# A change to a kernel

A Trainium2 kernel in raw Bass. Each change is traced through the code before it is run; then its result is given, and at the end why.

## The inputs

From the reference program:

~~~python
kernel_name = 'mk_prb_d2_jaxref_r8_4517a7'
~~~

The reference program's inputs, by name, type and shape:

~~~text
L0_attn_h: float32 [16, 256, 128]
L0_attn_Wqvk: float32 [128, 384]
L0_attn_Wo: float32 [128, 128]
L0_ffn_router_w: float32 [8, 128]
L0_ffn_router_b: float32 [8]
L0_ffn_W: float32 [8, 128, 256]
L0_ffn_V: float32 [8, 128, 256]
L0_ffn_W_out: float32 [8, 256, 128]
L1_attn_Wq: float32 [8, 16, 16]
L1_attn_Wk: float32 [8, 16, 16]
L1_attn_Wv: float32 [8, 16, 16]
L1_attn_W1: float32 [128, 128]
L1_attn_W2: float32 [128, 128]
L1_attn_gn_w: float32 [128]
L1_attn_gn_b: float32 [128]
L1_ffn_Wr: float32 [128, 8]
L1_ffn_br: float32 [8]
L1_ffn_W1: float32 [8, 128, 512]
L1_ffn_b1: float32 [8, 512]
L1_ffn_W2: float32 [8, 512, 128]
L1_ffn_b2: float32 [8, 128]
~~~

## The kernel

This version passes the check below. Parts that the changes do not touch are left out, as marked.

~~~python
from contextlib import ExitStack
import concourse.bass as bass
from concourse import mybir
F32 = mybir.dt.float32
F32R = mybir.dt.float32r
BF16 = mybir.dt.bfloat16
U32 = mybir.dt.uint32
ALU = mybir.AluOpType
ACT = mybir.ActivationFunctionType
AX = mybir.AxisListType
ds = bass.ds
P = 128
B, S, D = 16, 256, 128
N = B * S
NT = N // P
TB = S // P
EPS = 1e-5
H0, HD0 = 16, 8
H1, HD1 = 8, 16
E = 8
FH0 = 256
CAP = 256
# ... lines 23 to 29 stand in the diff
TOP_P = 0.8
NEG = -1e30
# ... lines 32 to 40 stand in the diff
BLK = 512
NB = N // BLK
TPB = BLK // P
ARRIVE = (0, 2, 4, 10, B)
# ... lines 45 to 47 left out
def build(nc, a, out):
    ctx = ExitStack()
    with ctx:
        def sb(name, shape, dt=F32, where=ctx):
            return where.enter_context(nc.sbuf_tensor(name, shape, dt))
        def sem(name):
            return ctx.enter_context(nc.semaphore(name))
# ... lines 55 to 63 left out
        ident_h = sb("ident_h", [P, P], BF16)
        mask_qk = sb("mask_qk", [P, P], BF16)
        mask_kq = sb("mask_kq", [P, P], BF16)
        before = sb("before", [P, P], BF16)
# ... lines 68 to 81 left out
        eps = sb("eps", [P, 1])
# ... lines 83 to 89 stand in the diff
        v_all = sb("v_all", [P, NT, H0 + 1, HD0], where=era)
        logits0 = sb("logits0", [P, NT, E], where=era)
# ... lines 92 to 94 left out
        rb0 = sb("rb0", [P, E], where=era)
        w_o = sb("w_o", [P, D], where=era)
        zero = sb("zero", [P, 512], where=era)
        places = sb("places", [P, P + 2 * NT + 1], where=era)
# ... lines 99 to 106 left out
        ones_t = sb("ones_t", [P, NT], where=era)
# ... lines 108 to 113 stand in the diff
        y_sb = xg
# ... lines 115 to 121 left out
        m8 = sb("m8", [P, 2, GH, TB], where=era)
        m_neg = sb("m_neg", [2 * GH, 4, P], BF16, where=era)
        q_st = sb("q_st", [P, PAIRS, 2 * GH, S], BF16, where=era)
        k_st = sb("k_st", [P, PAIRS, 2 * GH, S], BF16, where=era)
# ... lines 126 to 133 left out
        with ExitStack() as part:
            stats1 = sb("stats1", [P, NT, 6], where=part)
# ... lines 136 to 143 stand in the diff
        gT = sb("gT", [P, 2 * P], where=era)
# ... lines 145 to 182 left out
        ps = ctx.enter_context(nc.psum_tensor("ps", [P, 8, 512], F32))
# ... lines 184 to 199 left out
        v_put = sem("v_put")
# ... lines 201 to 208 stand in the diff
        v_here = sem("v_here")
        rden_done = sem("rden_done")
        wvn_done, wo_mm, at_put, x_attn, x1_done = (sem(n) for n in ("wvn_done", "wo_mm", "at_put", "x_attn", "x1_done"))
        out_done = sem("out_done")
        rows_marked, tiles_marked, tiles_known, slots_mm = (sem(n) for n in ("rows_marked", "tiles_marked", "tiles_known", "slots_mm"))
        expert_rows, xgt_mm, xgt_put = (sem(n) for n in ("expert_rows", "xgt_mm", "xgt_put"))
# ... lines 215 to 221 stand in the diff
        qk1_mm, qk1_scaled, qk1_hi, qk1_res, qk1_mid, qk1_lo = (
# ... lines 223 to 241 left out
        def num(g): return g[0] * RING + g[1]
        def div(g, by): return g[0] * (RING // by) + g[1] // by
# ... lines 244 to 262 stand in the diff
            return not known(g) or num(g) >= n
# ... lines 264 to 267 left out
        def within(g, total):
            return not known(g) or num(g) < total
# ... lines 270 to 272 left out
        def known_block(j): return j if isinstance(j, int) else None
# ... lines 274 to 280 left out
        def run_sequences(eng, step, peel=0):
# ... lines 282 to 302 left out
        TAIL0 = 4
        TAIL1 = 7
        SUMS = 5
        PARTS = 8
# ... lines 307 to 310 left out
        def ps_s(c): return ps[:, c, :]
        def ps_st(c): return ps[:, 3 + c, :]
        def ahead_of_all(g): return known(g) and num(g) == 1
        ps_o = ps[:, 6, 0:S]
# ... lines 315 to 321 stand in the diff
        def _(sp):
            for c, part_in in enumerate(x_in):
                tiles = slice(ARRIVE[c] * TB, ARRIVE[c + 1] * TB)
                sp.dma_start(x[:, tiles, :], a["h"][:, tiles, :]).then_inc(part_in, 16)
# ... lines 326 to 378 left out
            def clear(c):
                rows = y_tok.rearrange("(p r) d -> p (r d)", p=P).rearrange("p (c n k) -> p c n k", c=CLEARS, k=512)
                sp.dma_start(rows[:, c], zero[:, :].unsqueeze(1).broadcast_to([P, 2 * N * D // P // CLEARS // 512, 512])).then_inc(cleared, 16)
            def bring_experts(k, brought):
                sp.wait_ge(y_out, SLOTS // P * 16)
# ... lines 384 to 390 stand in the diff
                    load_expert(0, num(g) - 2)
                    load_expert(1, num(g) - 2)
                if known(g) and num(g) == E + 2:
# ... lines 394 to 409 stand in the diff
            def load_first(e):
                sp.dma_start(w1_first[:, :], a["w1_first"][:, ds(e, 1), :].rearrange("p o f -> p (o f)")).then_inc(first_in, 16)
# ... lines 412 to 444 left out
            for b in range(B - 4, B):
                keep_parts1(b, b % 4)
                for n, after in ((2, B - 4), (3, B - 1)):
                    if b == after:
                        sp.wait_ge(qk1_stored[n], 32)
# ... lines 450 to 456 stand in the diff
                    load_sequence(div(far, 2), at(far, RING) // 2, stack1_in[at(far, RING) // 2])
# ... lines 458 to 501 left out
        def _(pool):
# ... lines 503 to 523 left out
            def put_values(b, u):
                for t in range(TB):
                    last = nc.gpsimd.tensor_copy(v_ring[:, u, t, :, 0:HD0],
                                                 v_all[:, ds(b * TB + t, 1), 0:H0, :].rearrange("p o h d -> p (o h) d"))
                last.then_inc(v_here, 1)
# ... lines 529 to 540 stand in the diff
                                            in_offset=bass.IndirectOffsetOnAxis(ap=tok_in[:, c:c + 1], axis=0)).then_inc(expert_rows, 16)
            def give_back(e):
                pool.wait_ge(y_put, e + 1)
# ... lines 544 to 563 stand in the diff
# ... lines 564 to 617 left out
            def add_expert(j, e):
                pool.wait_ge(yv, j * E + e + 1)
                if e:
                    if e > 1:
                        pool.wait_ge(summed, j * (E - 1) + e - 1)
                    nc.gpsimd.tensor_tensor(acc[:, :], acc[:, :], yt[:, e % 2, :], ALU.add).then_inc(summed, 1)
# ... lines 624 to 633 left out
        def _(act):
# ... lines 635 to 668 left out
            def negate_max(g):
                act.wait_ge(mtr_done, num(g) + 1)
                if past(g, 4):
                    act.wait_ge(mrow_in[at(g, 4)], div(g, 4) * 16)
                nc.scalar.activation(m_neg[:, at(g, 4), :], ps_m, ACT.Copy, scale=-1.0).then_inc(mneg_done, 1)
            def evacuate(g):
# ... lines 675 to 677 left out
                nc.scalar.activation(o_ring[:, at(g, 2), :], ps_o, ACT.Copy).then_inc(o_evac, 1)
            def put_heads0(b, u):
                act.wait_ge(wv_mm, b + 1)
                if not isinstance(b, int) or b >= 2:
                    act.wait_ge(wo_mm, b - 1)
                nc.scalar.activation(wvn[:, u, :], ps_wv, ACT.Copy).then_inc(wvn_done, 1)
            wait_kept(act, 1)
# ... lines 685 to 704 stand in the diff
                for c in range(SLOTS // 512):
                    act.wait_ge(xgt_mm, c + 1)
                    nc.scalar.activation(xgT[:, c * 512:(c + 1) * 512], ps[:, c, :], ACT.Copy).then_inc(xgt_put, 1)
# ... lines 708 to 715 left out
# ... lines 716 to 724 stand in the diff
# ... lines 725 to 784 left out
            def evacuate1(g):
                act.wait_ge(pv1_done, num(g) + 1)
                if past(g, 2):
                    act.wait_ge(turned1, num(g) - 1)
# ... lines 789 to 795 stand in the diff
                b = due(g, 5)
                if b is not None:
# ... lines 798 to 841 left out
        def _(dve):
# ... lines 843 to 899 left out
            def then(instruction):
                step[0] += 1
                instruction.then_inc(routed, 1)
                dve.wait_ge(routed, step[0])
# ... lines 904 to 910 stand in the diff
                    then(nc.vector.scalar_tensor_tensor(out=left, in0=picked[:, 0, :, :], scalar=-3e38, in1=logits0[:, :, :],
                                                        op0=ALU.mult, op1=ALU.add))
                best = r_s[:, 2 + c, 0, :]
                then(nc.vector.tensor_reduce(best, left, AX.X, ALU.max))
                then(nc.vector.tensor_tensor(r_a[:, 0, :, :], left, best.unsqueeze(2).broadcast_to(by_expert), ALU.is_equal))
            def pick_first(c):
                then(nc.vector.tensor_tensor(r_a[:, 1, :, :], r_a[:, 0, :, :], rank_e[:, 1, :].unsqueeze(1).broadcast_to(by_expert), ALU.mult))
                then(nc.vector.tensor_reduce(r_s[:, 4, 0, :], r_a[:, 1, :, :], AX.X, ALU.max))
                last = nc.vector.tensor_tensor(picked[:, c, :, :], r_a[:, 1, :, :], r_s[:, 4, 0, :].unsqueeze(2).broadcast_to(by_expert), ALU.is_equal)
                then(last)
                if c:
                    nc.vector.tensor_tensor(chosen[:, :, :], picked[:, 0, :, :], picked[:, 1, :, :], ALU.add).then_inc(counted, 1)
                    nc.vector.tensor_tensor(r_s[:, 0, 0, :], r_s[:, 3, 0, :], r_s[:, 2, 0, :], ALU.subtract).then_inc(pick_d, 1)
# ... lines 924 to 929 left out
            place, expert, row, tile_of, second = (r_s[:, k, :, :] for k in (3, 4, 5, 6, 7))
# ... lines 931 to 942 left out
            def index_in():
                nc.vector.tensor_reduce(place, r_a[:, :, :, :], AX.X, ALU.add)
                then(nc.vector.tensor_reduce(expert, r_b[:, :, :, :], AX.X, ALU.add))
# ... lines 946 to 951 stand in the diff
                some = slice(n * 2 * NT // MARKS, (n + 1) * 2 * NT // MARKS)
                shape = [P, 2 * NT // MARKS, P]
                nc.vector.tensor_tensor(of_row[:, some, :], row.rearrange("p c t -> p (c t)")[:, some].unsqueeze(2).broadcast_to(shape),
                                        places[:, 0:P].unsqueeze(1).broadcast_to(shape), ALU.is_equal).then_inc(rows_marked, 1)
            def index_out():
                dve.wait_ge(slots_mm, 1)
                whole, empty, beyond, less = (tok[:, k, :] for k in range(4))
                then(nc.vector.tensor_copy(less, ps_slots[:, ST:2 * ST]))
                then(nc.vector.scalar_tensor_tensor(out=whole, in0=less, scalar=float(P), in1=ps_slots[:, 0:ST], op0=ALU.mult, op1=ALU.add))
                nc.vector.tensor_scalar(empty, whole, 0.5, NOWHERE, ALU.is_lt, ALU.mult)
# ... lines 962 to 973 stand in the diff
                then(nc.vector.scalar_tensor_tensor(out=w_v, in0=rb1_s[:, 0:H1].unsqueeze(2).broadcast_to([P, H1, HD1]), scalar=-1.0 / HD1,
                                                    in1=w_v, op0=ALU.mult, op1=ALU.add))
            def split_layer1(parts, src):
                hi, lo = parts
                then(nc.vector.tensor_copy(r32(hi[:, :]), src))
                nc.vector.tensor_tensor(r32(lo[:, :]), src, hi[:, :], ALU.subtract).then_inc(consts_ready, 1)
            def row_max(g):
# ... lines 981 to 1046 stand in the diff
                dve.wait_ge(o_turned, num(g) + 1)
                if k == 0 and past(g, 8):
                    dve.wait_ge(wv_mm, div(g, GPB0) - 1)
                heads = ps_tok.rearrange("p (t h r) -> p t h r", t=TB, h=GH)
                nc.vector.reciprocal(rden[:, at(g, 2), :, :], heads[:, :, :, HD0]).then_inc(inverted, 1)
                dve.wait_ge(inverted, num(g) + 1)
                nc.vector.tensor_tensor(wv_tok[:, u, :, k * GH * HD0:(k + 1) * GH * HD0].rearrange("p t (h d) -> p t h d", h=GH),
# ... lines 1054 to 1082 stand in the diff
                        dve.wait_ge(gated, e)
                    nc.vector.tensor_tensor(act_t[:, :, :].rearrange("p c t -> p (c t)"), ps[:, 2 + e % 2, :],
                                            act_s[:, :, :].rearrange("p c t -> p (c t)"), ALU.mult).then_inc(gate_s, 1)
# ... lines 1086 to 1088 left out
                    nc.vector.tensor_tensor(act_g[:, e % 2, :, :].rearrange("p c t -> p (c t)"), ps[:, e % 2, :],
                                            act_t[:, :, :].rearrange("p c t -> p (c t)"), ALU.mult).then_inc(gated, 1)
                    if e == 2:
                        centre_values()
                    if e == 3:
# ... lines 1094 to 1100 stand in the diff
                dve.wait_ge(rstd_ready, 2 * B + 2 * n - 1)
                nc.vector.scalar_tensor_tensor(out=shift[:, tiles], in0=moments[:, tiles, 0], scalar=-1.0, in1=rstd[:, tiles],
                                               op0=ALU.mult, op1=ALU.mult).then_inc(rstd_ready, 1)
# ... lines 1104 to 1129 left out
                    shift_of(2, LATE)
# ... lines 1131 to 1137 stand in the diff
                    if past(g, 2):
                        dve.wait_ge(pv1_done, num(g) - 1)
                    nc.vector.tensor_tensor(sc[:, u, 0:2, :].rearrange("p c (h t) -> p (c h) t", h=GH),
                                            ps[:, 3 * u:3 * u + 2, :].rearrange("p c (h t) -> p (c h) t", h=GH),
                                            upto[:, :].unsqueeze(1).broadcast_to([P, 2 * GH, P]), ALU.mult).then_inc(masked, 1)
# ... lines 1143 to 1257 left out
        def _(pe):
# ... lines 1259 to 1280 left out
            pe.wait_ge(consts_ready, 5)
# ... lines 1282 to 1303 stand in the diff
                last.then_inc(s_done, 1)
            def turn_max(g):
# ... lines 1306 to 1317 stand in the diff
                qs, ks = (st[0:R0 + 1, r // 2, (r % 2) * GH:(r % 2) * GH + GH, :] for st in (q_st, k_st))
                if past(g, 1):
# ... lines 1320 to 1341 stand in the diff
                    pe.wait_ge(o_evac, num(g))
                    pe.wait_ge(wv_put, num(g))
                for h in range(GH):
# ... lines 1345 to 1350 stand in the diff
                                            start=False, stop=True, skip_group_check=True)
# ... lines 1352 to 1393 stand in the diff
                last.then_inc(slots_mm, 1)
            def turn_out(g):
                pe.wait_ge(o_evac, num(g) + 1)
                for t in range(TB):
                    last = nc.tensor.transpose(ps_tok[:, t * P:(t + 1) * P], o_ring[:, at(g, 2), t * P:(t + 1) * P], ident[:, :])
                last.then_inc(o_turned, 1)
# ... lines 1400 to 1411 left out
            def middle():
# ... lines 1413 to 1440 left out
                for e in range(E):
                    if e + 1 < E:
# ... lines 1443 to 1449 stand in the diff
                pe.wait_ge(xl_put, b + 1)
# ... lines 1451 to 1522 left out
            def hidden(j, m):
# ... lines 1524 to 1530 left out
                if known_block(j) != 0 or m >= 4:
# ... lines 1532 to 1538 stand in the diff
# ... lines 1539 to 1623 left out
    at = np.arange(P)
# ... lines 1625 to 1668 left out
~~~

## The check

Each version is built for the chip and then run in the instruction-level simulator with its race detector on. The run must end, and the outputs must be finite and agree with the reference within bounds. A version can fail by a data race, a semaphore race, a deadlock, NaN or inf, wrong values, a read of memory that it has not written, or a refusal by the build. The simulator fills memory that was never written with NaN and refuses most reads of bytes that still belong to an earlier tile. The race detector takes semaphore waits and drains, with what follows from them, as order. Queue order serves between TensorE's matmuls and transposes, except in the row-tile case below; on another engine it does not order a compute instruction's write after an earlier compute instruction's read, whatever the distance. It also counts as data races, when nothing orders them, two engines on one PSUM bank and 32-partition quadrant, reads included; two matmuls from different row tiles of one tiling mode into one bank and quadrant; and two Pool instructions in which different Q7 cores both read or both write the same 16 partitions, the cores being counted from each operand's start partition. A wait on an engine's compute instruction covers its earlier compute instructions. Most reads of SBUF or PSUM bytes last written under another tensor's name are refused, padding included.

## Change 1, to the kernel above

~~~diff
--- before.py
+++ after.py
@@ -23,7 +23,7 @@
 SLOTS = E * CAP
 ST = SLOTS // P
 NOWHERE = 2e6
-MARKS = 8
+MARKS = 16
 CLEARS = 8
 FH1 = 512
 FC = FH1 // P
@@ -32,9 +32,15 @@
 GH = 4
 G0 = B * H0 // GH
 G1 = B * H1 // GH
-MIDDLE = 3
+MIDDLE = 4
 GPB0 = H0 // GH
 RING = 8
+COUNT = 4
+MARK = 10
+FIND = 20
+COLLECTS = 24
+GIVES = MIDDLE * RING
+BRING = GIVES + RING
 PAIRS = RING // 2
 R0 = 9 * HD0
 R1 = 8 * HD1
@@ -83,7 +89,6 @@
         warm = sb("warm", [P, 1])
         rb1_s = sb("rb1_s", [P, H1])
         gates = sb("gates", [P, NT, E])
-        pick_p = sb("pick_p", [P, 2, NT])
         era = ExitStack()
         w1_raw = sb("w1_raw", [P, 2 * P + PROJ1], where=era)
         y_top = sb("y_top", [P, NT, D], where=era)
@@ -108,6 +113,10 @@
         tok_in = sb("tok_in", [P, ST], U32, where=era)
         tok_out = sb("tok_out", [P, ST], U32, where=era)
         tok = sb("tok", [P, 4, ST], where=era)
+        pick_p = sb("pick_p", [P, 2, NT], where=era)
+        r_rest = sb("r_rest", [P, 2 * NT], where=era)
+        p_parts = sb("p_parts", [P, 3, 2 * NT], BF16, where=era)
+        p_slot = sb("p_slot", [P, ST], where=era)
         y_more = sb("y_more", [P, NT, D], where=era)
         xg = y_more[:, 0:ST, :]
         xgT = y_more[:, ST:NT, :].rearrange("p t c -> p (t c)")
@@ -136,8 +145,8 @@
             o_ring = sb("o_ring", [P, 2, S], where=part)
             probs = sb("probs", [P, 2, 3, 512], where=part)
             in_tile = sb("in_tile", [P, 2 * NT, ST], BF16, where=part)
-            of_tile = sb("of_tile", [P, 2 * NT, 2, ST], BF16, where=part)
-            of_row = sb("of_row", [P, 2 * NT, P], BF16, where=part)
+            of_tile = sb("of_tile", [P, 2 * NT, 5, ST], BF16, where=part)
+            of_row = y_top.rearrange("p t d -> p (t d)").bitcast(BF16).rearrange("p (n r) -> p n r", r=P)
         era.close()
         era = ExitStack()
         x_hl = sb("x_hl", [P, 2, N], where=era)
@@ -201,8 +210,10 @@
         ones_row = sem("ones_row")
         qk_stored = [sem(f"qk_stored{v}") for v in range(4)]
         stack_in = [sem(f"stack_in{r}") for r in range(PAIRS)]
+        early_done, early_max = sem("early_done"), sem("early_max")
         s_done, max_done, mtr_done, mneg_done = sem("s_done"), sem("max_done"), sem("mtr_done"), sem("mneg_done")
         mrow_in = [sem(f"mrow_in{r}") for r in range(4)]
+        early_cut, late_cut = sem("early_cut"), sem("late_cut")
         st_done, exp_done, pv_done, o_evac = sem("st_done"), sem("exp_done"), sem("pv_done"), sem("o_evac")
         o_turned, wv_put, wv_mm = sem("o_turned"), sem("wv_put"), sem("wv_mm")
         inverted = sem("inverted")
@@ -215,7 +226,7 @@
         up_mm, sig_done, gate_s, gated, down_mm, y_put = (sem(n) for n in ("up_mm", "sig_done", "gate_s", "gated", "down_mm", "y_put"))
         routed, counted, indexed, pick_d, pick_e = (sem(n) for n in ("routed", "counted", "indexed", "pick_d", "pick_e"))
         gathered = [sem(f"gathered{u}") for u in range(2)]
-        cleared, y_out, last_rows = sem("cleared"), sem("y_out"), sem("last_rows")
+        cleared, y_out = sem("cleared"), sem("y_out")
         x1_half = sem("x1_half")
         xh_put, xl_put = sem("xh_put"), sem("xl_put")
         p1_mm = sem("p1_mm")
@@ -244,19 +255,27 @@
         def plus(g, k): return g[0], g[1] + k
         def at(g, size): return g[1] % size
         def known(g): return isinstance(g[0], int)
-        def run_slots(eng, total, slot, middle=None, peel=1, tail=0):
-            for n in range(peel * RING):
+        def run_groups(slot, middle=None, tail=0):
+            for n in range(G0 + tail):
+                if n == MIDDLE * RING and middle is not None:
+                    middle()
                 slot((0, n))
-            last = total // RING - 1
-            stretches = [(peel, last)] if middle is None else [(peel, MIDDLE), (MIDDLE, MIDDLE + 1), (MIDDLE + 1, last)]
-            for k, (first, end) in enumerate(stretches):
-                if k == 1:
-                    middle()
-                with eng.Fori(first, end) as i:
-                    for r in range(RING):
-                        slot((i, r), late=k == 2)
+        def run_slots(eng, total, slot, tail=0):
+            for n in range(RING):
+                slot((0, n))
+            with eng.Fori(1, total // RING - 1) as i:
+                for r in range(RING):
+                    slot((i, r))
             for n in range(total - RING, total + tail):
-                slot((0, n), late=True)
+                slot((0, n))
+        def pair_added(b):
+            return BRING + 2 + b + (2 if b >= 12 else 0)
+        def pair_counted(b):
+            return BRING + 4 + b if b < 12 else 4 * b + 10 - 2 * (b > 12) if b < B - 1 else 4 * b + 7
+        def by_table(g):
+            return known(g) and COLLECTS <= num(g) < GIVES + RING
+        def cut(g):
+            return num(g) + 1 - (0 if known(g) and num(g) < COLLECTS else GIVES + RING - COLLECTS)
         def half_ring(g, after):
             return (g[1] - after) // 2 % 2
         def past(g, n):
@@ -315,7 +334,7 @@
         ps_tok = ps[:, 6, S:2 * S]
         ps_wv = ps[:, 7, P:P + S]
         ps_m = ps[0:2 * GH, 7, 0:P]
-        ps_slots = ps[:, 7, P + S:P + S + 2 * ST]
+        ps_slots = ps[:, 7, P + S:P + S + 5 * ST]
         def ps_count(n): return ps[:, 6 + n, S:2 * S]
         qk_rows = qk_parts.rearrange("b c i (d a h) t -> b c (i d) a (h t)", d=HD0, a=2)
         @block.sync
@@ -384,7 +403,7 @@
                 for c, y in enumerate((y_top, y_more)):
                     sp.dma_start(y[:, ds(k * (NT // 8), NT // 8), :],
                                  y_tok[ds(k * (N // 8) + c * N, N // 8)].rearrange("(t p) d -> p t d", p=P)).then_inc(brought, 16)
-            def slot(g, late=False):
+            def slot(g):
                 if within(plus(g, 2), G0):
                     move_max(plus(g, 2))
                 if known(g) and 0 <= num(g) - 2 < E:
@@ -394,16 +413,17 @@
                     sp.wait_ge(zeroed, 5)
                 if known(g) and 0 <= num(g) - E - 2 < CLEARS:
                     clear(num(g) - E - 2)
-                if late and not known(g) and g[1] % GPB0 == 0:
-                    bring_experts(div(plus(g, -(MIDDLE + 1) * RING), GPB0), gathered[g[1] // GPB0 % 2])
-                if known(g) and num(g) in (G0 - RING, G0 - RING + 2):
-                    bring_experts((num(g) - (G0 - RING)) // 2 + 6, last_rows)
+                if 0 <= num(g) - BRING < 16 and num(g) % 2 == 0:
+                    k = (num(g) - BRING) // 2
+                    if k >= 2:
+                        sp.wait_ge(x1_half, 4 * (k - 1))
+                    bring_experts(k, gathered[k % 2])
                 if g[1] % 2 == 1 and within(plus(g, 7), G0):
                     far = plus(g, 7)
                     sp.wait_ge(st_done, num(g) + 1)
                     load_pair(div(far, GPB0), at(far, GPB0) // 2, at(far, RING) // 2)
-            run_slots(sp, G0, slot, lambda: None, peel=2)
-            sp.wait_ge(x1_done, 2)
+            run_groups(slot)
+            sp.wait_ge(x1_done, 8)
             sp.dma_start(gam[:, :, :], a["gam"]).then_inc(late_in, 16)
             def load_raw(name, e, u):
                 sp.dma_start(w_raw[:, u, :], a[name][:, ds(e, 1), :].rearrange("p o f -> p (o f)")).then_inc(raw_in[u], 16)
@@ -450,7 +470,7 @@
                         load_sequence(n, n, stack1_in[n])
             for v in range(4):
                 sp.wait_ge(qk1_stored[v], 16 * (B // 4 + 1))
-            def slot(g, late=False):
+            def slot(g):
                 if g[1] % 2 == 1 and within(plus(g, 7), G1):
                     far = plus(g, 7)
                     sp.wait_ge(s1_done, num(g) + 1)
@@ -529,12 +549,21 @@
             pool.wait_ge(v_put, B + CREDIT)
             for u in range(2):
                 put_values(u, u)
-            def mark_tiles():
+            def mark_tiles(n):
                 pool.wait_ge(tiles_marked, 1)
-                nc.gpsimd.tensor_tensor(of_tile[:, :, 0, :], in_tile[:, :, :],
-                                        places[:, P + 2 * NT:].unsqueeze(2).broadcast_to([P, 2 * NT, ST]), ALU.mult).then_inc(tiles_known, 1)
-                nc.gpsimd.tensor_tensor(of_tile[:, :, 1, :], in_tile[:, :, :],
-                                        places[:, P:P + 2 * NT].unsqueeze(2).broadcast_to([P, 2 * NT, ST]), ALU.mult).then_inc(tiles_known, 1)
+                some = slice(n % 2 * NT, n % 2 * NT + NT)
+                what = (places[:, P + 2 * NT:].broadcast_to([P, NT]), places[:, P + some.start:P + some.stop],
+                        p_parts[:, 0, some], p_parts[:, 1, some], p_parts[:, 2, some])[n // 2]
+                nc.gpsimd.tensor_tensor(of_tile[:, some, n // 2, :], in_tile[:, some, :], what.unsqueeze(2).broadcast_to([P, NT, ST]), ALU.mult)\
+                  .then_inc(tiles_known, 1)
+            def add_experts(b):
+                pool.wait_ge(gathered[b // 2 % 2], b // 4 * 32 + 32)
+                if b <= 12:
+                    pool.wait_ge(x_attn, b + 1)
+                tiles = x[:, b * TB:(b + 1) * TB, :]
+                for c, y in enumerate((y_top, y_more)):
+                    pool.wait_ge(x1_half, b * 2 + c)
+                    nc.gpsimd.tensor_tensor(tiles, tiles, y[:, b * TB:(b + 1) * TB, :], ALU.add).then_inc(x1_half, 1)
             def collect(first, end):
                 for c in range(first, end):
                     pool.indirect_dma_start(out=xg[:, c, :], out_offset=None, in_=x_rows,
@@ -544,20 +573,32 @@
                 for c in range(2 * e, 2 * e + 2):
                     pool.indirect_dma_start(out=y_tok, out_offset=bass.IndirectOffsetOnAxis(ap=tok_out[:, c:c + 1], axis=0),
                                             in_=y_sb[:, c, :], in_offset=None, bounds_check=2 * N - 1, oob_is_err=False).then_inc(y_out, 16)
-            for b in range(B - 2):
-                pool.wait_ge(pv_done, (b + 1) * GPB0)
-                put_values(b + 2, b % 2)
-                if b == 0:
-                    mark_tiles()
-                if b == 2:
+            def cut_off(tiles, done):
+                nc.gpsimd.affine_select(tiles, tiles, pattern=[[0, GH], [1, P]], compare_op=ALU.is_ge, fill=0.0, base=0, channel_multiplier=-1)\
+                  .then_inc(done, 1)
+            def slot(g):
+                if within(g, G0) and not by_table(g):
+                    pool.wait_ge(exp_done, num(g) + 1)
+                    cut_off(probs[:, at(g, 2), 1:3, :].rearrange("p c (h k) -> p (c h) k", h=2)[:, :, 0:P], early_cut)
+                    cut_off(probs[:, at(g, 2), 0, :].rearrange("p (h k) -> p h k", h=GH), late_cut)
+                if g[1] % GPB0 == 1 and past(g, GPB0 + 1) and within(plus(g, GPB0 - 1), G0):
+                    pool.wait_ge(pv_done, num(g) - 1)
+                    put_values(div(plus(g, GPB0 - 1), GPB0), (g[1] // GPB0 + 1) % 2)
+                if 0 <= num(g) - MARK < 10:
+                    mark_tiles(num(g) - MARK)
+                if known(g) and num(g) == COLLECTS:
                     pool.wait_ge(indexed, 1)
                     wait_kept(pool, 1)
-                if b in (2, 3):
-                    collect((b - 2) * ST // 2, (b - 1) * ST // 2)
-                if b == MIDDLE * RING // GPB0 - 1:
+                if known(g) and COLLECTS <= num(g) < COLLECTS + ST // 2:
+                    collect(2 * (num(g) - COLLECTS), 2 * (num(g) - COLLECTS) + 2)
+                if known(g) and num(g) == GIVES:
                     pool.wait_ge(cleared, CLEARS * 16)
-                    for e in range(E):
-                        give_back(e)
+                if known(g) and GIVES <= num(g) < GIVES + E:
+                    give_back(num(g) - GIVES)
+                for b in range(B):
+                    if pair_added(b) == num(g):
+                        add_experts(b)
+            run_groups(slot, tail=TAIL0)
             def low1(b, v):
                 pool.wait_ge(qk1_mid, b + 1)
                 nc.gpsimd.tensor_tensor(qk1_p[:, v, :, 2, :], qk1_rest[:, v % 2, :, :], qk1_p[:, v, :, 1, :], ALU.subtract).then_inc(qk1_lo, 1)
@@ -685,20 +726,20 @@
             act.wait_ge(qk_lo, B + CREDIT)
             for n in range(2):
                 negate_max((0, n))
-            def slot(g, late=False):
-                if within(plus(g, 2), G0):
-                    negate_max(plus(g, 2))
+            def slot(g):
+                if g[1] % GPB0 == 2 and past(g, 6):
+                    put_heads0(div(plus(g, -6), GPB0), 1 - g[1] // GPB0 % 2)
                 if within(g, G0):
                     act.wait_ge(st_done, num(g) + 1)
                     if past(g, 2):
                         act.wait_ge(pv_done, num(g) - 1)
                     nc.scalar.activation(probs[:, at(g, 2), :, :], ps[:, 3:6, :], ACT.Exp, scale=float(D) ** -0.5)\
                       .then_inc(exp_done, 1)
-                if g[1] % GPB0 == 2 and past(g, 6):
-                    put_heads0(div(plus(g, -6), GPB0), 1 - g[1] // GPB0 % 2)
+                if within(plus(g, 2), G0):
+                    negate_max(plus(g, 2))
                 if past(g, 1) and within(plus(g, -1), G0):
                     evacuate(plus(g, -1))
-                if known(g) and num(g) == 1:
+                if num(g) == COUNT + 1:
                     act.wait_ge(pick_d, 1)
                     nc.scalar.activation(r_s[:, 1, 0, :], r_s[:, 0, 0, :], ACT.Exp).then_inc(pick_e, 1)
             def middle():
@@ -716,9 +757,10 @@
                 put_down(E - 1)
             def put_down(e):
                 act.wait_ge(down_mm, e + 1)
-                nc.scalar.activation(y_sb[:, 2 * e:2 * e + 2, :].rearrange("p c d -> p (c d)"), ps[:, 4 + e % 2, 0:2 * D], ACT.Copy)\
-                  .then_inc(y_put, 1)
-            run_slots(act, G0, slot, middle, peel=2, tail=TAIL0)
+                for c in range(2 * e, 2 * e + 2):
+                    last = nc.scalar.activation(y_sb[:, c, :], ps[:, 4 + e % 2, (c - 2 * e) * D:(c - 2 * e + 1) * D], ACT.Copy, scale=p_slot[:, c:c + 1])
+                last.then_inc(y_put, 1)
+            run_groups(slot, middle, TAIL0)
             def deviation1(n, tiles):
                 act.wait_ge(var_ready, n)
                 nc.scalar.activation(std[:, tiles], var[:, tiles], ACT.Sqrt).then_inc(std_ready, 1)
@@ -789,7 +831,7 @@
                 nc.scalar.activation(o1_ring[:, at(g, 2), :], ps_o1, ACT.Copy).then_inc(o1_evac, 1)
             act.wait_ge(lg1_put, B + CREDIT)
             act.wait_ge(late_in, 11 * 16)
-            def slot(g, late=False):
+            def slot(g):
                 u = at(g, 2)
                 if known(g) and num(g) == 1:
                     act.wait_ge(qk1_lo, B + CREDIT)
@@ -904,7 +946,8 @@
             by_expert = [P, NT, E]
             dve.wait_ge(v_put, B + CREDIT)
             dve.wait_ge(w_in, 5 * 16)
-            then(nc.vector.tensor_tensor(logits0[:, :, :], v_all[:, :, H0, :], rb0[:, :].unsqueeze(1).broadcast_to(by_expert), ALU.add))
+            def add_router_bias():
+                then(nc.vector.tensor_tensor(logits0[:, :, :], v_all[:, :, H0, :], rb0[:, :].unsqueeze(1).broadcast_to(by_expert), ALU.add))
             def mark_best(c):
                 left = r_b[:, 0, :, :] if c else logits0[:, :, :]
                 if c:
@@ -946,6 +989,7 @@
                 then(nc.vector.tensor_scalar(second, place, P - 0.5, None, ALU.is_gt))
                 nc.vector.scalar_tensor_tensor(out=row, in0=second, scalar=float(-P), in1=place, op0=ALU.mult, op1=ALU.add)
                 then(nc.vector.scalar_tensor_tensor(out=tile_of, in0=expert, scalar=float(CAP // P), in1=second, op0=ALU.mult, op1=ALU.add))
+            def mark_tiles():
                 nc.vector.tensor_tensor(in_tile[:, :, :], tile_of.rearrange("p c t -> p (c t)").unsqueeze(2).broadcast_to([P, 2 * NT, ST]),
                                         places[:, 0:ST].unsqueeze(1).broadcast_to([P, 2 * NT, ST]), ALU.is_equal).then_inc(tiles_marked, 1)
             def mark_rows(n):
@@ -962,12 +1006,20 @@
                 then(nc.vector.tensor_scalar(beyond, whole, N + 0.5, float(N), ALU.is_gt, ALU.mult))
                 nc.vector.scalar_tensor_tensor(out=tok_out[:, :], in0=whole, scalar=-1.0, in1=empty, op0=ALU.add, op1=ALU.add)
                 then(nc.vector.scalar_tensor_tensor(out=less, in0=whole, scalar=-1.0, in1=beyond, op0=ALU.add, op1=ALU.subtract))
-                nc.vector.tensor_scalar(tok_in[:, :], less, 0.0, None, ALU.max).then_inc(indexed, 1)
+                then(nc.vector.tensor_scalar(tok_in[:, :], less, 0.0, None, ALU.max))
+                then(nc.vector.tensor_copy(p_slot[:, :], ps_slots[:, 2 * ST:3 * ST]))
+                then(nc.vector.tensor_tensor(p_slot[:, :], p_slot[:, :], ps_slots[:, 3 * ST:4 * ST], ALU.add))
+                nc.vector.tensor_tensor(p_slot[:, :], p_slot[:, :], ps_slots[:, 4 * ST:5 * ST], ALU.add).then_inc(indexed, 1)
             def weigh_experts():
                 dve.wait_ge(pick_e, 1)
                 then(nc.vector.tensor_scalar(r_s[:, 2, 0, :], r_s[:, 1, 0, :], 1.0, None, ALU.add))
                 then(nc.vector.reciprocal(pick_p[:, 0, :], r_s[:, 2, 0, :]))
                 then(nc.vector.tensor_tensor(pick_p[:, 1, :], r_s[:, 1, 0, :], pick_p[:, 0, :], ALU.mult))
+                whole, rest = pick_p.rearrange("p c t -> p (c t)"), r_rest[:, :]
+                then(nc.vector.tensor_copy(p_parts[:, 0, :], whole))
+                then(nc.vector.tensor_tensor(rest, whole, p_parts[:, 0, :], ALU.subtract))
+                then(nc.vector.tensor_copy(p_parts[:, 1, :], rest))
+                then(nc.vector.tensor_tensor(p_parts[:, 2, :], rest, p_parts[:, 1, :], ALU.subtract))
             def centre_values():
                 w_v = w1_raw[:, 2 * P:3 * P].rearrange("p (h d) -> p h d", h=H1)
                 then(nc.vector.tensor_reduce(rb1_s[:, 0:H1], w_v, AX.X, ALU.add))
@@ -981,66 +1033,71 @@
                 row_max_first(g)
                 row_max_second(g)
             def row_max_first(g):
-                dve.wait_ge(s_done, num(g) + 1)
+                dve.wait_ge(early_done, num(g) + 1)
                 if past(g, 2):
                     dve.wait_ge(mtr_done, num(g) - 1)
                 first = 3 if ahead_of_all(g) else 0
-                nc.vector.tensor_reduce(m8[:, at(g, 2), :, 0], ps[:, first, :].rearrange("p (h k) -> p h k", h=GH), AX.X, ALU.max)
+                nc.vector.tensor_reduce(m8[:, at(g, 2), :, 0], ps[:, first, :].rearrange("p (h k) -> p h k", h=GH), AX.X, ALU.max).then_inc(early_max, 1)
             def row_max_second(g):
+                dve.wait_ge(s_done, num(g) + 1)
                 first = 3 if ahead_of_all(g) else 0
                 nc.vector.tensor_reduce(m8[:, at(g, 2), :, 1], ps[:, first + 1:first + 3, :].rearrange("p c (h k) -> p (c h) k", h=2),
                                         AX.X, ALU.max).then_inc(max_done, 1)
-            mark_best(0)
-            pick_first(0)
             row_max((0, 0))
             row_max((0, 1))
-            row_max((0, 2))
-            mark_best(1)
+            row_max_first((0, 2))
             def variance_of(tiles):
-                dve.wait_ge(x1_done, tiles.stop // (NT // 8))
+                dve.wait_ge(x1_done, tiles.stop)
                 for t in range(tiles.start, tiles.stop):
                     nc.vector.bn_aggr(moments[:, t, :], stats1[:, t, :]).then_inc(moments_done, 1)
                 dve.wait_ge(moments_done, NT + tiles.stop)
                 nc.vector.tensor_scalar(var[:, tiles], moments[:, tiles, 1], EPS, None, ALU.add).then_inc(var_ready, 1)
-            def slot(g, late=False):
-                if known(g) and num(g) == 1:
+            def stats_of(b):
+                dve.wait_ge(x1_half, (b + 1) * 2)
+                dve.wait_ge(x_attn, b + 1)
+                for t in range(b * TB, (b + 1) * TB):
+                    nc.vector.bn_stats(stats1[:, t, :], x[:, t, :]).then_inc(x1_done, 1)
+            def slot(g):
+                n = num(g)
+                if within(plus(g, 2), G0) and n != MIDDLE * RING:
+                    row_max_second(plus(g, 2))
+                if n == COUNT:
                     take_counts()
+                if n == FIND + 1:
+                    index_out()
+                if n % GPB0 == 3 and n >= 7:
+                    add_attention(div(plus(g, -7), GPB0))
+                if n >= 2 and within(plus(g, -2), G0):
+                    divide(plus(g, -2))
                 if within(plus(g, 3), G0):
                     row_max_first(plus(g, 3))
-                if past(g, 2) and within(plus(g, -2), G0):
-                    divide(plus(g, -2))
-                if within(plus(g, 3), G0):
-                    row_max_second(plus(g, 3))
-                if known(g) and num(g) == 0:
+                if n == 0:
+                    add_router_bias()
+                    mark_best(0)
+                if n == 1:
+                    pick_first(0)
+                if n == 2:
+                    mark_best(1)
+                if n == 3:
                     pick_first(1)
-                if known(g) and num(g) == 3:
+                if n == COUNT + 1:
                     count_ahead()
+                if n == COUNT + 2:
                     pick_places()
-                if known(g) and num(g) == 4:
+                if n == COUNT + 3:
                     index_in()
-                if known(g) and num(g) == 10:
+                if n == COUNT + 4:
+                    mark_tiles()
                     weigh_experts()
-                if known(g) and num(g) == 13:
-                    index_out()
-                if known(g) and 0 <= num(g) - 5 < MARKS:
-                    mark_rows(num(g) - 5)
-                if g[1] % GPB0 == 3 and past(g, 7):
-                    add_attention(div(plus(g, -7), GPB0))
-                if late and not known(g) and g[1] % GPB0 >= 2:
-                    add_expert(div(plus(g, -(MIDDLE + 1) * RING), GPB0), g[1] // GPB0 % 2, g[1] % GPB0 - 2)
-                if late and not known(g) and g[1] % GPB0 == 3:
-                    stats_of(div(plus(g, -(MIDDLE + 1) * RING), GPB0))
-                if known(g) and num(g) in (G0 - 4, G0 - 3):
-                    add_expert(6, 0, num(g) - (G0 - 4))
-                if known(g) and num(g) == G0 - 3:
-                    stats_of(6)
-                if known(g) and num(g) == G0 - 2:
+                for m in range(MARKS):
+                    if MARK - 1 + m * (FIND - MARK + 1) // MARKS == n:
+                        mark_rows(m)
+                for b in range(B):
+                    if pair_counted(b) == n:
+                        stats_of(b)
+                if n == G0 - 4:
                     variance_of(EARLY)
-                if known(g) and num(g) in (G0, G0 + 1):
-                    add_expert(7, 1, num(g) - G0)
-                if known(g) and num(g) == G0 + 3:
-                    dve.wait_ge(x_attn, B)
-                    stats_of(7)
+                if n == G0 + 3:
                     variance_of(LATE)
             def divide(g):
                 k, u = at(g, GPB0), at(g, RING) // GPB0
@@ -1054,29 +1111,12 @@
                                         heads[:, :, :, 0:HD0], rden[:, at(g, 2), :, :].unsqueeze(3).broadcast_to([P, TB, GH, HD0]), ALU.mult).then_inc(wv_put, 1)
             def add_attention(b):
                 dve.wait_ge(wo_mm, b + 1)
-                if known_block(b) == B - 1:
-                    dve.wait_ge(x1_half, 2 * NT)
+                if b > 12:
+                    dve.wait_ge(x1_half, (b + 1) * 2)
                 tiles = x[:, ds(b * TB, TB), :]
                 nc.vector.tensor_tensor(tiles, tiles, ps_wv.rearrange("p (t c) -> p t c", t=TB), ALU.add).then_inc(x_attn, 1)
-            def add_expert(k, u, c):
-                if c == 0:
-                    dve.wait_ge(x_attn, B - 1 if known_block(k) == 7 else k * 2 + 2)
-                    if isinstance(k, int):
-                        dve.wait_ge(last_rows, 4 * 16)
-                    else:
-                        dve.wait_ge(gathered[u], (k - u) * 16 + 32)
-                for v in range(NT // 8):
-                    tile = ds(k * (NT // 8) + v, 1)
-                    row = x[:, tile, :].rearrange("p o c -> p (o c)")
-                    nc.vector.scalar_tensor_tensor(out=row, in0=(y_top, y_more)[c][:, tile, :].rearrange("p o c -> p (o c)"),
-                                                   scalar=pick_p[:, c, tile], in1=row, op0=ALU.mult, op1=ALU.add).then_inc(x1_half, 1)
-                dve.wait_ge(x1_half, k * (NT // 4) + (c + 1) * (NT // 8))
-            def stats_of(k):
-                for v in range(NT // 8):
-                    tile = ds(k * (NT // 8) + v, 1)
-                    last = nc.vector.bn_stats(stats1[:, tile, :].rearrange("p o c -> p (o c)"), x[:, tile, :].rearrange("p o c -> p (o c)"))
-                last.then_inc(x1_done, 1)
             def middle():
+                row_max_second((0, MIDDLE * RING + 2))
                 for e in range(E):
                     dve.wait_ge(sig_done, e + 1)
                     if e >= 1:
@@ -1094,7 +1134,7 @@
                         split_layer1(w1_qk, w1_raw[:, 0:2 * P])
                     if e == 4:
                         split_layer1(w1_p, w1_raw[:, 2 * P:])
-            run_slots(dve, G0, slot, middle, peel=2, tail=TAIL0)
+            run_groups(slot, middle, TAIL0)
             def shift_of(n, tiles):
                 dve.wait_ge(std_ready, B + n)
                 nc.vector.reciprocal(rstd[:, tiles], std[:, tiles]).then_inc(rstd_ready, 1)
@@ -1131,7 +1171,7 @@
             run_sequences(dve, step1, peel=4)
             rest1(B - 1, 3)
             dve.wait_ge(qk1_res, B + CREDIT)
-            def slot(g, late=False):
+            def slot(g):
                 u = at(g, 2)
                 if within(g, G1):
                     dve.wait_ge(s1_done, num(g) + 1)
@@ -1282,22 +1322,31 @@
             pe.wait_ge(qk_res, B + CREDIT)
             pe.wait_ge(v_put, B + CREDIT)
             pe.wait_ge(ones_row, 16)
-            def scores(g):
+            def stacks(g):
                 r = at(g, RING)
-                qs, ks = (st[:, r // 2, (r % 2) * GH:(r % 2) * GH + GH, :] for st in (q_st, k_st))
-                if r % 2 == 0:
-                    pe.wait_ge(stack_in[r // 2], div(g, RING) * 64 + 64)
+                return (st[:, r // 2, (r % 2) * GH:(r % 2) * GH + GH, :] for st in (q_st, k_st))
+            def before_it(g): return 1 if known(g) and num(g) == 2 else num(g)
+            def scores_early(g):
+                if at(g, RING) % 2 == 0:
+                    pe.wait_ge(stack_in[at(g, RING) // 2], div(g, RING) * 64 + 64)
+                dst = (ps_st if ahead_of_all(g) else ps_s)(0)
+                if past(g, 2):
+                    pe.wait_ge(early_max, before_it(g))
+                nc.tensor.matmul(dst.rearrange("p (h k) -> p h k", h=GH), ident_h[:, :],
+                                 mask_qk[:, :].unsqueeze(1).broadcast_to([P, GH, P]), start=True, stop=False, skip_group_check=True)
+                qs, ks = stacks(g)
+                for h in range(GH):
+                    last = nc.tensor.matmul(dst[:, h * P:(h + 1) * P], qs[0:R0, h, 0:P], ks[0:R0, h, 0:P],
+                                            start=False, stop=True, skip_group_check=True)
+                last.then_inc(early_done, 1)
+            def scores_late(g):
                 dst = ps_st if ahead_of_all(g) else ps_s
                 if past(g, 2):
-                    pe.wait_ge(max_done, 1 if known(g) and num(g) == 2 else num(g))
-                nc.tensor.matmul(dst(0).rearrange("p (h k) -> p h k", h=GH), ident_h[:, :],
-                                 mask_qk[:, :].unsqueeze(1).broadcast_to([P, GH, P]), start=True, stop=False, skip_group_check=True)
+                    pe.wait_ge(max_done, before_it(g))
                 for c in (1, 2):
                     nc.tensor.matmul(dst(c).rearrange("p (h k) -> p h k", h=2)[:, :, P:S], ident_h[:, :],
                                      mask_qk[:, :].unsqueeze(1).broadcast_to([P, 2, P]), start=True, stop=False, skip_group_check=True)
-                for h in range(GH):
-                    nc.tensor.matmul(dst(0)[:, h * P:(h + 1) * P], qs[0:R0, h, 0:P], ks[0:R0, h, 0:P],
-                                     start=False, stop=True, skip_group_check=True)
+                qs, ks = stacks(g)
                 for h in range(GH):
                     last = nc.tensor.matmul(dst(1 + h // 2)[:, h % 2 * S:(h % 2 + 1) * S], qs[0:R0, h, P:S], ks[0:R0, h, :],
                                             start=False, stop=True, skip_group_check=True)
@@ -1306,12 +1355,12 @@
                 pe.wait_ge(max_done, num(g) + 1)
                 if past(g, 1):
                     pe.wait_ge(mneg_done, num(g))
+                if g[1] % GPB0 == 0 and past(g, 8):
+                    pe.wait_ge(wvn_done, div(plus(g, -8), GPB0) + 1)
+                if num(g) == FIND + 3:
+                    pe.wait_ge(indexed, 1)
                 if g[1] % GPB0 == 1 and past(g, 9):
-                    pe.wait_ge(wvn_done, div(plus(g, -9), GPB0) + 1)
-                if known(g) and num(g) == 16:
-                    pe.wait_ge(indexed, 1)
-                if g[1] % GPB0 == 2 and past(g, 10):
-                    pe.wait_ge(x_attn, div(plus(g, -10), GPB0) + 1)
+                    pe.wait_ge(x_attn, div(plus(g, -9), GPB0) + 1)
                 nc.tensor.transpose(ps_m, m8[:, at(g, 2), :, :].rearrange("p h t -> p (h t)"), ident[:, :]).then_inc(mtr_done, 1)
             def scores_t(g):
                 r = at(g, RING)
@@ -1320,22 +1369,26 @@
                     pe.wait_ge(exp_done, num(g))
                 else:
                     pe.wait_ge(max_done, 2)
-                nc.tensor.matmul(ps_st(0).rearrange("p (h k) -> p h k", h=GH), ident_h[:, :],
-                                 mask_kq[:, :].unsqueeze(1).broadcast_to([P, GH, P]), start=True, stop=False, skip_group_check=True)
-                for c in (1, 2):
-                    nc.tensor.matmul(ps_st(c).rearrange("p (h k) -> p h k", h=2)[:, :, 0:P], ident_h[:, :],
-                                     mask_kq[:, :].unsqueeze(1).broadcast_to([P, 2, P]), start=True, stop=False, skip_group_check=True)
+                if by_table(g):
+                    nc.tensor.matmul(ps_st(0).rearrange("p (h k) -> p h k", h=GH), ident_h[:, :],
+                                     mask_kq[:, :].unsqueeze(1).broadcast_to([P, GH, P]), start=True, stop=False, skip_group_check=True)
+                    for c in (1, 2):
+                        nc.tensor.matmul(ps_st(c).rearrange("p (h k) -> p h k", h=2)[:, :, 0:P], ident_h[:, :],
+                                         mask_kq[:, :].unsqueeze(1).broadcast_to([P, 2, P]), start=True, stop=False, skip_group_check=True)
                 pe.wait_ge(mrow_in[r % 4], div(g, 4) * 16 + 16)
                 for h in range(GH):
                     nc.tensor.matmul(ps_st(0)[:, h * P:(h + 1) * P], ks[:, h, P:S], qs[:, h, P:S],
-                                     start=False, stop=True, skip_group_check=True)
+                                     start=not by_table(g), stop=True, skip_group_check=True)
                 for h in range(GH):
                     last = nc.tensor.matmul(ps_st(1 + h // 2)[:, h % 2 * S:(h % 2 + 1) * S], ks[:, h, 0:P], qs[:, h, :],
-                                            start=False, stop=True, skip_group_check=True)
+                                            start=not by_table(g), stop=True, skip_group_check=True)
                 last.then_inc(st_done, 1)
             def weigh(g):
                 k, u = at(g, GPB0), at(g, RING) // GPB0
-                pe.wait_ge(exp_done, num(g) + 1)
+                if by_table(g):
+                    pe.wait_ge(exp_done, num(g) + 1)
+                else:
+                    pe.wait_ge(early_cut, cut(g))
                 if k == 0:
                     pe.wait_ge(v_here, div(g, GPB0) + 1)
                 if past(g, 1):
@@ -1345,6 +1398,8 @@
                     nc.tensor.matmul(ps_o[32 * h:32 * h + 2 * HD0, :], v_ring[:, u, 0, k * GH + h, :],
                                      probs[:, at(g, 2), 1 + h // 2, h % 2 * S:(h % 2 + 1) * S],
                                      start=True, stop=False, skip_group_check=True)
+                if not by_table(g):
+                    pe.wait_ge(late_cut, cut(g))
                 for h in range(GH):
                     last = nc.tensor.matmul(ps_o[32 * h:32 * h + 2 * HD0, P:S], v_ring[:, u, 1, k * GH + h, :],
                                             probs[:, at(g, 2), 0, h * P:(h + 1) * P],
@@ -1352,42 +1407,46 @@
                 last.then_inc(pv_done, 1)
             def count():
                 pe.wait_ge(counted, 1)
-                pe.wait_ge(mneg_done, 3)
+                pe.wait_ge(mneg_done, COUNT + 2)
+                pe.wait_ge(o_evac, COUNT - 1)
                 for n, lhs in enumerate((before, ones_h)):
                     last = nc.tensor.matmul(ps_count(n), lhs[:, :], chosen[:, :, :].rearrange("p t e -> p (t e)"), start=True, stop=True)
                 last.then_inc(counted, 1)
             for n in range(3):
-                scores((0, n))
+                scores_early((0, n))
+                scores_late((0, n))
                 if n:
                     turn_max((0, n - 1))
-            def slot(g, late=False):
-                if known(g) and num(g) == 1:
+            def slot(g):
+                if within(plus(g, 3), G0):
+                    scores_early(plus(g, 3))
+                if num(g) == COUNT:
                     count()
-                if within(plus(g, 3), G0):
-                    scores(plus(g, 3))
-                if known(g) and num(g) == 1:
-                    pe.wait_ge(counted, 3)
-                if past(g, 2) and within(plus(g, -2), G0):
-                    turn_out(plus(g, -2))
-                if within(plus(g, 2), G0):
-                    turn_max(plus(g, 2))
-                if within(g, G0):
-                    scores_t(g)
                 k, u = g[1] % GPB0, 1 - g[1] // GPB0 % 2
-                if k >= 2 and within(plus(g, 2), G0):
-                    pe.wait_ge(mneg_done, num(g) + 3)
-                if known(g) and num(g) == 13:
-                    pe.wait_ge(mneg_done, num(g) + 3)
-                    find_slots()
+                if k >= 2 and past(g, 6):
+                    pe.wait_ge(mneg_done, num(g) + 2 if within(plus(g, 1), G0) else G0)
                 if k == 2 and past(g, 6):
                     turn_heads(div(plus(g, -6), GPB0), u)
                 if k == 3 and past(g, 7):
                     attention_out(div(plus(g, -7), GPB0), u)
+                if within(g, G0):
+                    scores_t(g)
+                if num(g) == COUNT:
+                    pe.wait_ge(counted, 3)
+                if past(g, 2) and within(plus(g, -2), G0):
+                    turn_out(plus(g, -2))
+                if within(plus(g, 3), G0):
+                    scores_late(plus(g, 3))
+                if within(plus(g, 2), G0):
+                    turn_max(plus(g, 2))
+                if num(g) == FIND:
+                    pe.wait_ge(mneg_done, num(g) + 3)
+                    find_slots()
                 if past(g, 1) and within(plus(g, -1), G0):
                     weigh(plus(g, -1))
             def find_slots():
                 pe.wait_ge(rows_marked, MARKS)
-                pe.wait_ge(tiles_known, 2)
+                pe.wait_ge(tiles_known, 10)
                 for n in range(2 * NT):
                     last = nc.tensor.matmul(ps_slots, of_row[:, n, :], of_tile[:, n, :, :].rearrange("p u c -> p (u c)"),
                                             start=(n == 0), stop=(n == 2 * NT - 1), skip_group_check=True)
@@ -1443,7 +1502,7 @@
                         up(e + 1)
                     down(e)
                 pe.wait_ge(y_put, E)
-            run_slots(pe, G0, slot, middle, peel=2, tail=TAIL0)
+            run_groups(slot, middle, TAIL0)
             pe.wait_ge(x_attn, B)
             def transposes(b, u):
                 pe.wait_ge(xn_second, (b + 1) * TB)
@@ -1532,7 +1591,7 @@
                     pe.wait_ge(f_lo, n - 3)
                 three(ps[:, m % 4, :], [w[:, e, c * P:(c + 1) * P] for w in (w1_h, w1_l)],
                       [x_hl[:, i, ds(j * BLK, BLK)] for i in range(2)]).then_inc(h_mm, 1)
-            def slot(g, late=False):
+            def slot(g):
                 if within(g, G1):
                     scores1(g)
                 if known(g) and num(g) == G1 + 1:
~~~

### Trace

1. The diff, in order.
   - Constants: MARKS 16, MIDDLE 4, and COUNT, MARK, FIND, COLLECTS, GIVES=32, BRING=40.
   - SBUF: `pick_p` moves to the era. `r_rest`, `p_parts` and `p_slot` are new, `of_tile` widens to 5, and `of_row` becomes a view of `y_top`.
   - Semaphores: `early_done`, `early_max`, `early_cut`, `late_cut` are added and `last_rows` goes.
   - `run_groups` unrolls layer 0. `ps_slots` grows to 80 columns.
   - SP: new bring schedule, `x1_done` target 8.
   - Pool: cuts of `probs`, ten `mark_tiles`, expert adds.
   - ACT: reordered slot, scaled `put_down`.
   - DVE: split row max, routing moved, statistics per sequence.
   - PE: split scores, masks only when `by_table`, moved count and find.

2. Shapes. `y_top` holds 32*128 fp32 = 8192 bf16 = 64*128, so `of_row` fits exactly. ST=16, and `ps_slots` ends at 384+80=464, inside bank 7. SBUF changes by −16384 for `of_row`, +6144 for `of_tile` and about +700 for the small tensors, so it shrinks.

3. Start of the pipeline. PE runs early and late scores for groups 0, 1, 2, group 1 in banks 3 to 5. `scores_early(2)` waits `early_max` 1, which DVE gives in `row_max((0, 0))`. `row_max_first((0, 2))` needs `mtr_done` 1, from `turn_max(0)` after `scores_late(1)`. `scores_t(0)` waits `max_done` 2 before reusing banks 3 to 5. In slot 0, `scores_early(3)` needs `early_max` 3 (already given) and `scores_late(3)` needs `max_done` 3, the first DVE instruction of slot 0. No cycle.

4. Does the count collide in banks 6 and 7? At PE slot 4 `pe.wait_ge(mneg_done, COUNT + 2)` is 6: negations 0 to 5 are over, and `turn_max(5)` was the latest. `o_evac` 3 covers `evacuate(2)`. The other bank 6 reader, `divide(1)`, is covered because `weigh(2)` in slot 3 waits `wv_put` 2. DVE reads the counts in its slot 4, and PE waits `counted` 3 before `turn_out(2)`; `scores_t(4)` between them uses banks 3 to 5. `chosen` comes from DVE slot 3. Ordered, and no cycle.

5. `p_parts` read by Pool. `mark_tiles(n)` waits only `tiles_marked` 1, raised before `weigh_experts` writes `p_parts`. Is n=4 at Pool slot 14 early? Pool waits `exp_done` 15 there. That needs `st_done` 15, the moved maximum, hence negation 14 and `max_done` 15, which DVE gives in slot 12, after `weigh_experts` in slot 8. A wait on an engine's compute instruction covers its earlier compute instructions, so the read is ordered.

6. Finding slots. m=15 is marked at slot 9+165//16=19, so `rows_marked` reaches 16 by then. Pool marks ten times at slots 10 to 19. PE at slot 20 waits `mneg_done` 23 after `turn_max(22)`. Bank 7's other readers: `put_heads0(3)` is covered by `turn_max(20)` waiting `wvn_done` 4, and `add_attention(3)` by `turn_max(21)` waiting `x_attn` 4. DVE reads `ps_slots` in slot 21, and the next bank 7 write, `turn_max(23)`, waits `indexed`. DVE reaches `index_out` after `row_max_second(23)`, whose scores are from slot 20. Each add has one PSUM input, so the Trainium skill's limit in the PSUM page holds.

7. Turning heads. At slot n=4b+6 PE waits negations through n+1; `turn_max(n+2)` waits `wvn_done` b+1. At 4b+7, `turn_max(n+2)` waits `x_attn` b+1. In the tail, slot 63 waits 64 negations and later slots also 64, which is reached.

8. Cuts. Pool cuts groups 0 to 23 and 40 to 63. `cut(23)`=24, `cut(40)`=41−16=25, `cut(63)`=48, equal to the increments. ACT rewrites a `probs` slot only after `pv_done` of the group two back, which itself waited for both cuts. The kept condition is query−key ≥ 0, with keys on partitions, matching `mask_kq`. Unmasked logits enter Exp; fp32 overflow would need a raw excess near 1000 over the row's maximum. Nothing printed points to it.

9. With no mask, `start=not by_table(g)` gives each head `start=True` in one bank. The Trainium skill's PSUM page says the clear touches bits, not data, and no later matmul accumulates there. Values stand.

10. Middle. DVE skips `row_max_second(34)` in slot 32 and runs it at the start of `middle`; its scores are from PE slot 31, and `scores_late(35)` finds `max_done` 35. PE's waits at the head of `middle` are left out. Pool collects at slots 24 to 31 without needing the middle, and its slot 29 needs only `pv_done` 28. `give_back` runs in slots 32 to 39, and `put_values` at 33 needs `pv_done` 32, from PE slot 32, after experts that do not depend on it. `p_slot` is complete before `indexed`, on which PE waits before the down products.

11. Pair additions. Bring k is at SP slot 40+2k. k=2 waits `x1_half` 4, given by b=0,1 at Pool slots 42, 43; k=7 at slot 54 waits 24, given through b=11 at 53. Each reuse of `gathered[k % 2]` follows the prior adds, so 32, 64, 96, 128 are exact: b=15 waits 3*32+32=128. For b=11, attention is added in DVE slot 51 and Pool adds at 53. For b=12, 55 then 56. For b=13 Pool adds at 57 and DVE waits `x1_half` 28 at 59; for b=15, 59 then 67. Pool's second add waits 2b+1, so it is ordered behind the first.

12. Statistics. b=0 at slot 44, b=11 at 55, then 58, 60, 64, 67. At slot 60 `x1_done` is 28 and `variance_of(EARLY)` follows in the same slot. The ranges are left out, but the old placement after chunk 6 implies a stop of at most 28. The last reaches 32. Slot 67 exists with TAIL0=4, and `add_attention(15)` precedes it.

13. `y_top` reuse. The bring DMA waits all 256 of `y_out`, which follows `y_put`, the down products and hence `find_slots`, so PE's reads of `of_row` are over. DVE wrote those bytes under the same tensor, so the name is right.

14. ACT's pick exponential now runs in slot 5 beside DVE routing. It touches `r_s` rows 0 and 1; the printed routing uses rows 3 to 7, and DVE takes row 1 after `pick_e`. `count_ahead` and `pick_places` have bodies left out.

15. SP's `x1_done` 8 counts tiles where 2 counted chunks of four, the same eight tiles. What the second era's tensors now lie over cannot be formed from the printed lines.

16. The riskiest new access is Pool's read of `p_parts` behind only `tiles_marked`; `pool.wait_ge(exp_done, num(g) + 1)` in the slot closes it. What stays open is the layout under left-out second-era tensors. The forecast is a pass.

Verdict before the run: it passes the check (chance of passing: 72 in 100).

### Result

The version passed the check. It also gave the right result on a Trainium2 chip.

## Why change 1 passed

A near version failed with a semaphore race:

~~~text
SemaphoreRace: SP (I-446) increments semaphore 184:gathered0 from 32 to 48 and is not ordered after Pool (I-1262)'s wait for it >= 32, which can be met by SP (I-422) (incremented it to 16), SP (I-423) (incremented it to 32) and also by SP (I-423) (incremented it to 32) and this update: on hardware the wait may pass after either.
~~~

From that version to this one:

~~~diff
--- before.py
+++ after.py
@@ -270,5 +270,5 @@
                 slot((0, n))
         def pair_added(b):
-            return BRING + 2 + b if b != 12 else 4 * b + 8
+            return BRING + 2 + b + (2 if b >= 12 else 0)
         def pair_counted(b):
             return BRING + 4 + b if b < 12 else 4 * b + 10 - 2 * (b > 12) if b < B - 1 else 4 * b + 7
@@ -416,4 +416,6 @@
                 if 0 <= num(g) - BRING < 16 and num(g) % 2 == 0:
                     k = (num(g) - BRING) // 2
+                    if k >= 2:
+                        sp.wait_ge(x1_half, 4 * (k - 1))
                     bring_experts(k, gathered[k % 2])
                 if g[1] % 2 == 1 and within(plus(g, 7), G0):
~~~

The weak place is the reuse of two semaphores by eight bring-ins. Each `bring_experts(k, gathered[k % 2])` adds 32, and Pool waits `b // 4 * 32 + 32`. `gathered0` therefore reaches 32 after k=0, and k=2 starts it towards 64.

In the near version nothing held k=2 behind Pool's wait, or behind all the increments of k=0 that the wait counts. The message reports exactly this: SP (I-446) raises `gathered0` from 32 to 48, unordered after Pool (I-1262)'s wait for >= 32. That I-446 belongs to k=2 follows from the count.

The rule is the message's: a wait must not be meetable by a later, unordered increment. The Trainium skill's DMA page gives the related hazard of DMAs in flight sharing one semaphore.

`sp.wait_ge(x1_half, 4 * (k - 1))` prevents it. For k=2 it asks for 4, and Pool raises `x1_half` to 4 only after b=0 and 1 have passed their waits. For k=7 it asks for 24, reached by b=11 in Pool slot 53, before SP slot 54.

The `pair_added` line matters too. The old form placed b=13 at slot 55 and b=12 at 56, yet b=13 waits `x1_half` 26, which b=12 supplies. By the code that would block; the message does not show it (not run). Now they stand at 57 and 56.

The trace in hindsight. The forecast was right. Step 11 decided it: it ran the bring-ins against `x1_half`, found that each reuse follows the prior adds, and placed b=12, 13 and 15 at Pool slots 56, 57 and 59. Those values recount correctly.

Step 14 is false in "the printed routing uses rows 3 to 7": `mark_best(0)` writes row 2, `pick_first` writes row 0 when c is 1, and `weigh_experts` writes row 2. Row 0 is complete before `pick_d`, so the order stands.

Step 12 inferred an EARLY stop of at most 28, and steps 10, 14 and 15 met left-out lines. The passing check settles these for this version, second-era layout included. Step 16 named the `p_parts` read as riskiest; the near run points to `gathered` instead.

To carry over. When DMA completions alternate between two semaphores with rising targets, check that the issuer of each reuse waits on something the consumer signals only after its wait on the previous target, or waits for that target itself. Also check that the consumer's slot formula keeps the order its own chained waits require.
